# A change to a kernel

A Trainium2 kernel in raw Bass. Each change is traced through the code before it is run; then its result is given, and at the end why.

## The inputs

From the reference program:

~~~python
kernel_name = 'mk_adaln_d1_jaxref_r8_e971c3'
~~~

The reference program's inputs, by name, type and shape:

~~~text
L0_attn_x: float32 [1, 2048, 256]
L0_attn_w_qa: float32 [256, 96]
L0_attn_q_a_norm_w: float32 [96]
L0_attn_w_qb: float32 [96, 3072]
L0_attn_w_kva: float32 [256, 128]
L0_attn_kv_a_norm_w: float32 [64]
L0_attn_w_kvb: float32 [64, 4096]
L0_attn_w_o: float32 [2048, 256]
L0_ffn_w_gate: float32 [256, 8]
L0_ffn_wi_0: float32 [8, 256, 128]
L0_ffn_wi_1: float32 [8, 256, 128]
L0_ffn_wo: float32 [8, 128, 256]
L0_c: float32 [1, 256]
L0_wmod: float32 [256, 1536]
~~~

## The kernel

This version passes the check below. Parts that the changes do not touch are left out, as marked.

~~~python
import math
from contextlib import ExitStack
import numpy as np
import concourse.bass as bass
import concourse.mybir as mybir
F32 = mybir.dt.float32
F32R = mybir.dt.float32r
BF16 = mybir.dt.bfloat16
F16 = mybir.dt.float16
U32 = mybir.dt.uint32
ACT = mybir.ActivationFunctionType
ALU = mybir.AluOpType
AXX = mybir.AxisListType.X
P = 128
S, D = 2048, 256
H, QL, KVL = 16, 96, 64
DN, DR, DV = 128, 64, 128
E, M = 8, 128
NT = S // P
NP = H // 2
KD = D // P
BT = 4
NB = NT // BT
BW = BT * P
SCALE = 1.0 / math.sqrt(DN + DR)
LN_EPS, RMS_EPS = 1e-5, 1e-6
MASKED = -1.0e30
P_SHIFT = 10 * math.log(2.0)
NG = NT // BT
ITEMS = [(g + NG * j, h) for g in range(NG) for j in ((0, 1, 2, 3) if g % 2 else (3, 2, 1, 0)) for h in range(2)]
NI = len(ITEMS)
CHUNKS = []
FIRST = []
for _k, (_i, _h) in enumerate(ITEMS):
    FIRST.append(len(CHUNKS))
    for _c in range(_i // 4 + 1):
        CHUNKS.append((_k, _c, min(4, _i + 1 - 4 * _c)))
NC = len(CHUNKS)
FIRST.append(NC)
S_RING, P_RING, PT_RING, MX_RING = 5, 8, 5, 8
assert NC % S_RING == NC % P_RING == NC % PT_RING == NI % MX_RING == 0
CREDIT = 32
ROUNDS = range(2, NI + 2)
PREP = {2 * BT * c + (3 if c % 2 else 2): c for c in range(NG)}
PART_ROUNDS = (0, 1, 2)
ADD_ROUND = 3
PREP_READS = ({"v": 1, "a": 1}, {"v": 1, "a": 1}, {"v": 1})
def chunks_of(item):
    ahead, k = divmod(item, NI)
    return [ahead * NC + s for s in range(FIRST[k], FIRST[k + 1])]
def evac_on_vector(s):
    return s % 4 == 3
def low_on_vector(s):
    return s % 4 == 1
def prep_parts(r):
    return [(c, part) for start, c in PREP.items() for part, after in enumerate(PART_ROUNDS) if start + after == r]
def prep_sums(r):
    return [c for start, c in PREP.items() if start + ADD_ROUND == r]
USES = []
for _r in ROUNDS:
    USES += [("t", s) for s in chunks_of(_r - 1)] + [("q", c, part) for c, part in prep_parts(_r)]
NU = len(USES)
assert NU % 2 == 0
USE = {u: n for n, u in enumerate(USES)}
def use_of(s):
    turn, at = divmod(s - FIRST[1], NC)
    return turn * NU + USE["t", FIRST[1] + at]
def readers(u):
    if u[0] == "q":
        return PREP_READS[u[2]]
    return {"v" if evac_on_vector(u[1]) else "a": 1}
def reads(e, n):
    return sum(readers(u).get(e, 0) for u in USES[:n])
READS = {e: reads(e, NU) for e in "av"}
FIRST_READS = {e: sum(r.get(e, 0) for r in PREP_READS) for e in "av"}
BASE_READS = {e: CREDIT + FIRST_READS[e] + READS[e] - reads(e, NU - FIRST[1]) for e in "av"}
BASE_USES = CREDIT + len(PREP_READS) + FIRST[1]
def lows(e, n):
    return sum(low_on_vector(s) == (e == "v") for s in range(n))
LOWS = {e: lows(e, NC) for e in "vp"}
MANY = [s for s in range(NC) if ITEMS[CHUNKS[s][0]][0] >= 4]
def adaln_block_kernel(nc, x, w_qa, q_norm, w_qb, w_kva, kv_norm, w_kvb, w_o, w_gate, wi_0, wi_1, wo, c, wmod,
                       cos_t, sin_t, cos_k, sin_k, out):
    stack = ExitStack()
    def sb(scope, name, shape, dt=F32):
        return scope.enter_context(nc.sbuf_tensor(name, shape, dt))
    def sem(name):
        return stack.enter_context(nc.semaphore(name))
    with stack:
        bank = [stack.enter_context(nc.psum_tensor(f"bank{n}", [P, BW], F32)) for n in range(8)]
        lat = sb(stack, "lat", [P, NT, H * KVL])
        w_vo = sb(stack, "w_vo", [P, NP, D])
        rowsum = sb(stack, "rowsum", [P, NT, H + 2, 4])
        ident = sb(stack, "ident", [P, P])
        gates = sb(stack, "gates", [P, 2, D])
        modc = sb(stack, "modc", [P, 4, KD])
        neg_half = sb(stack, "neg_half", [P, 2 * BT])
        turnstile = sb(stack, "turnstile", [P, 1])
        attn = ExitStack()
        kt_a_hi = sb(attn, "kt_a_hi", [P, S], F32R)
        kt_a_lo = sb(attn, "kt_a_lo", [P, S], F32R)
        kt_b_hi = sb(attn, "kt_b_hi", [P, S], F32R)
        kt_b_lo = sb(attn, "kt_b_lo", [P, S], F32R)
        ql_hi = sb(attn, "ql_hi", [QL, NG, BT, P], F32R)
        ql_lo = sb(attn, "ql_lo", [QL, NG, BT, P], F32R)
        values = sb(attn, "values", [P, NT, 2 * KVL], F16)
        cos2 = sb(attn, "cos2", [P, S])
        sin2 = sb(attn, "sin2", [P, S])
        ident16 = sb(attn, "ident16", [P, P], BF16)
        mask16 = sb(attn, "mask16", [P, P], BF16)
        wq_dram = nc.dram_tensor("wq_parts", (2, NP + 1, QL, 3 * P), F32, kind="Internal").ap()
        prepare(nc, sb, sem, locals())
        attend(nc, sb, sem, locals())
        attn.close()
        experts(nc, sb, sem, locals())
def prepare(nc, sb, sem, k):
    bank, lat, ident, modc, gates, neg_half = k["bank"], k["lat"], k["ident"], k["modc"], k["gates"], k["neg_half"]
    turnstile = k["turnstile"]
    w_vo, wq_dram, values, ident16, mask16 = k["w_vo"], k["wq_dram"], k["values"], k["ident16"], k["mask16"]
    kt = [(k["kt_a_hi"], k["kt_a_lo"]), (k["kt_b_hi"], k["kt_b_lo"]), (k["ql_hi"], k["ql_lo"])]
    with ExitStack() as own:
        flat = lat[:, :, :].rearrange("p t n -> p (t n)")
        ends = np.cumsum([0, H * (DN + DR), H * (DN + DV), H * D, KD * 6 * D, NT * DR, NT * DR]).tolist()
        wqb, wkvb, wov, wm, ck, sk = (flat[:, a:b] for a, b in zip(ends[:-1], ends[1:]))
        wqb = wqb[0:QL].rearrange("p (h n) -> p h n", h=H)
        wkvb = wkvb[0:KVL].rearrange("p (h n) -> p h n", h=H)
        wov = wov.rearrange("p (h n) -> p h n", h=H)
        wm = wm.rearrange("p (k n) -> p k n", k=KD)
        ck = ck.rearrange("p (t n) -> p t n", t=NT)
        sk = sk.rearrange("p (t n) -> p t n", t=NT)
        xs = sb(own, "xs", [P, NT, D])
        wa = sb(own, "wa", [P, KD, QL + KVL + DR])
        qnw = sb(own, "qnw", [QL, 1])
        kvnw = sb(own, "kvnw", [KVL, 1])
        wqb_t = sb(own, "wqb_t", [P, H, QL])
        wk_t = sb(own, "wk_t", [P, H, KVL])
        wv_t = sb(own, "wv_t", [P, H, KVL])
        wq_hi = sb(own, "wq_hi", [QL, NP, 3 * P], F32R)
        wq_lo = sb(own, "wq_lo", [QL, NP, 3 * P], F32R)
        ccol = sb(own, "ccol", [P, KD])
        csilu = sb(own, "csilu", [P, KD])
        crep = sb(own, "crep", [P, KD, P])
        stats = sb(own, "stats", [P, BT, 6])
        mv = sb(own, "mv", [P, BT, 2])
        rstd = sb(own, "rstd", [P, BT])
        junk = sb(own, "junk", [P, BT, QL + KVL])
        ms = sb(own, "ms", [P, BT, 2])
        rms = sb(own, "rms", [P, BT, 2])
        gate_place, xn_place, ht_place = (w[:, :, :].rearrange("p h n -> p (h n)") for w in (wv_t, wqb_t, wk_t))
        sign = gate_place[:, 0:2 * D].rearrange("p (a n) -> p a n", a=2)
        size = gate_place[:, 2 * D:4 * D].rearrange("p (a n) -> p a n", a=2)
        xn = xn_place[:, 0:BT * D].rearrange("p (t n) -> p t n", t=BT)
        qn = xn_place[:, BT * D:BT * (D + QL)].rearrange("p (t n) -> p t n", t=BT)
        ht = ht_place.rearrange("p (k n) -> p k n", k=KD)
        n_kk = BT * (2 * KVL + DR)
        kk = gate_place[:, 0:n_kk].rearrange("p (t n) -> p t n", t=BT)
        krot = gate_place[:, n_kk:n_kk + BT * DR].rearrange("p (t n) -> p t n", t=BT)
        ld_mod, ld_x, ld_qb, ld_kvb = sem("ld_mod"), sem("ld_x"), sem("ld_qb"), sem("ld_kvb")
        ld_o, ld_a, ld_rope, consts, wq_out = sem("ld_o"), sem("ld_a"), sem("ld_rope"), sem("consts"), sem("wq_out")
        silu_c, crep_ok, mod_mm, mod_ok, gate_ok = (sem(n) for n in ("silu_c", "crep_ok", "mod_mm", "mod_ok", "gate_ok"))
        gate_in, gate_parts, wscaled, wt_mm = sem("gate_in"), sem("gate_parts"), sem("wscaled"), sem("wt_mm")
        wt_a, wt_v, abs_mm, wqh_ok, wql_ok = sem("wt_a"), sem("wt_v"), sem("abs_mm"), sem("wqh_ok"), sem("wql_ok")
        vo_mm, vo_ok = sem("vo_mm"), sem("vo_ok")
        st_ok, mv_ok, var_ok, rstd_ok, xn_ok, xt_mm = (sem(n) for n in ("st_ok", "mv_ok", "var_ok", "rstd_ok", "xn_ok", "xt_mm"))
        ht_ok, a_mm, ms_ok, mse_ok, rms_ok, kk_v, kk_ok, kk_mm, hi_ok, lo_ok, vh_ok, vl_ok = (
            sem(n) for n in ("ht_ok", "a_mm", "ms_ok", "mse_ok", "rms_ok", "kk_v", "kk_ok", "kk_mm", "hi_ok", "lo_ok", "vh_ok", "vl_ok"))
        groups = [("q", g) for g in range(4)] + [("k", g) for g in range(2)] + [("v", g) for g in range(2)]
        def group_out(kind, g):
            if kind == "q":
                return wqb_t[:, 4 * g:4 * g + 4, :], bank[g][:, :].rearrange("p (h n) -> p h n", h=4)[:, :, 0:QL]
            n = 4 + g if kind == "k" else 6 + g
            to = wk_t if kind == "k" else wv_t
            return to[:, 8 * g:8 * g + 8, :], bank[n][:, :].rearrange("p (h n) -> p h n", h=8)
        even, odd = (wqb.rearrange("p (g two) n -> p g two n", two=2)[:, :, :, DN:].rearrange(
            "p g two (i e) -> p g two i e", e=2)[:, :, :, :, e] for e in range(2))
        def pair_cols(w, at, e):
            return w[:, :, at:at + DR].rearrange("p g (i e) -> p g i e", e=2)[:, :, :, e]
        moves = []
        for at, hd in ((KVL, 0), (P, 1)):
            moves += [(at, 0, even[:, :, hd], 1.0), (at, 1, odd[:, :, hd], 1.0)]
        for at, hd in ((2 * P, 1), (2 * P + DR, 0)):
            moves += [(at, 0, odd[:, :, hd], -1.0), (at, 1, even[:, :, hd], 1.0)]
        def block_of(w, n, b):
            return w[:, :, bass.ds(b, 1), :].rearrange("p g a n -> p g (a n)") if n == 2 else w[:, bass.ds(b * BW, BW)]
        def product_of(n):
            return bank[0][0:QL, :].rearrange("p (g n) -> p g n", n=P) if n == 2 else bank[6 + n][:, :]
        def abs_view(w, g, hd):
            at = 0 if hd == 0 else P + DR
            return w[:, 4 * g:4 * g + 4, at:at + KVL], bank[g][0:QL, :].rearrange(
                "p (j two n) -> p j two n", two=2, n=KVL)[:, :, hd, :]
        with nc.Block() as block:
            @block.sync
            def _(sp):
                for kd in range(KD):
                    sp.dma_start(ccol[:, kd:kd + 1], k["c"][0, kd * P:kd * P + P].rearrange("(p a) -> p a", a=1)).then_inc(ld_mod, 16)
                sp.dma_start(wm, k["wmod"].rearrange("(k p) n -> p k n", p=P)).then_inc(ld_mod, 16)
                sp.dma_start(qnw[:, :], k["q_norm"].rearrange("(p a) -> p a", a=1)).then_inc(ld_qb, 16)
                sp.dma_start(wqb, k["w_qb"].rearrange("p (h n) -> p h n", h=H)).then_inc(ld_qb, 16)
                sp.dma_start(wa[:, :, 0:QL], k["w_qa"].rearrange("(k p) n -> p k n", p=P)).then_inc(ld_a, 16)
                sp.dma_start(wa[:, :, QL:], k["w_kva"].rearrange("(k p) n -> p k n", p=P)).then_inc(ld_a, 16)
                sp.dma_start(wov, k["w_o"].rearrange("(h p) n -> p h n", p=P)).then_inc(ld_o, 16)
                sp.wait_ge(wqh_ok, 4 + len(moves))
                sp.wait_ge(wql_ok, 4 + len(moves))
                for part, w in enumerate((wq_hi, wq_lo)):
                    raw = w[:, :, :].bitcast(F32)
                    sp.dma_start(wq_dram[part, 0:NP].rearrange("g p n -> p g n"), raw).then_inc(wq_out, 16)
                    sp.dma_start(wq_dram[part, NP:NP + 1].rearrange("g p n -> p g n"), raw[:, 0:1, :]).then_inc(wq_out, 16)
                sp.wait_ge(wq_out, 64)
            @block.gpsimd
            def _(pool):
                pool.memset(ident[:, :], 0.0).then_inc(consts, 1)
                pool.memset(ident16[:, :], 0.0).then_inc(consts, 1)
                pool.memset(mask16[:, :], 0.0).then_inc(consts, 1)
                pool.memset(neg_half[:, :], -0.5).then_inc(consts, 1)
                pool.wait_ge(consts, 4)
                for m in (ident, ident16):
                    pool.affine_select(out=m[:, :], in_=m[:, :], compare_op=ALU.not_equal, fill=1.0, base=0,
                                       pattern=[[-1, P]], channel_multiplier=1).then_inc(consts, 1)
                pool.affine_select(out=mask16[:, :], in_=mask16[:, :], compare_op=ALU.is_ge, fill=MASKED, base=0,
                                   pattern=[[-1, P]], channel_multiplier=1).then_inc(consts, 1)
                with pool.Fori(0, NB) as b:
                    pool.wait_ge(var_ok, b + 1)
                    pool.tensor_tensor(out=rstd[:, :], in0=rstd[:, :], in1=neg_half[:, 0:BT], op=ALU.pow).then_inc(rstd_ok, 1)
                    pool.wait_ge(mse_ok, b + 1)
                    pool.tensor_tensor(out=rms[:, :, :].rearrange("p t n -> p (t n)"),
                                       in0=rms[:, :, :].rearrange("p t n -> p (t n)"), in1=neg_half[:, :],
                                       op=ALU.pow).then_inc(rms_ok, 1)
                    pool.wait_ge(kk_v, b * 12 + 12)
                    pool.tensor_tensor(out=kk[:, :, KVL:KVL + DR], in0=kk[:, :, KVL:KVL + DR], in1=krot[:, :, :],
                                       op=ALU.add).then_inc(kk_ok, 1)
                    vb = values[:, bass.ds(b * BT, BT), :]
                    pool.tensor_copy(vb[:, :, 0:KVL], kk[:, :, 0:KVL]).then_inc(vh_ok, 1)
                    pool.wait_ge(vh_ok, b + 1)
                    pool.tensor_tensor(out=vb[:, :, KVL:], in0=kk[:, :, 0:KVL], in1=vb[:, :, 0:KVL],
                                       op=ALU.subtract).then_inc(vl_ok, 1)
            @block.scalar
            def _(act):
                act.dma_start(xs[:, :, :], k["x"].rearrange("a (t p) d -> p (a t) d", p=P)).then_inc(ld_x, 16)
                act.dma_start(kvnw[:, :], k["kv_norm"].rearrange("(p a) -> p a", a=1)).then_inc(ld_kvb, 16)
                act.dma_start(wkvb, k["w_kvb"].rearrange("p (h n) -> p h n", h=H)).then_inc(ld_kvb, 16)
                act.dma_start(ck[:, :, :], k["cos_k"].rearrange("(t p) n -> p t n", p=P)).then_inc(ld_rope, 16)
                act.dma_start(sk[:, :, :], k["sin_k"].rearrange("(t p) n -> p t n", p=P)).then_inc(ld_rope, 16)
                for half in range(2):
                    act.dma_start(k["cos2"][half * DR:half * DR + DR, :], k["cos_t"]).then_inc(ld_rope, 16)
                    act.dma_start(k["sin2"][half * DR:half * DR + DR, :], k["sin_t"]).then_inc(ld_rope, 16)
                act.wait_ge(ld_mod, 16 * (KD + 1))
                act.activation(csilu[:, :], ccol[:, :], ACT.Silu).then_inc(silu_c, 1)
                for n, (kind, g) in enumerate(groups):
                    if n % 2 == 0:
                        act.wait_ge(wt_mm, n + 1)
                        to, of = group_out(kind, g)
                        act.activation(to, of, ACT.Copy).then_inc(wt_a, 1)
                act.wait_ge(wscaled, 2)
                for at, e, of, sgn in moves:
                    act.activation(pair_cols(wq_hi, at, e), of, ACT.Copy, scale=sgn).then_inc(wqh_ok, 1)
                for g in range(2):
                    act.wait_ge(abs_mm, g + 1)
                    for hd in range(2):
                        to, of = abs_view(wq_hi, g, hd)
                        act.activation(to, of, ACT.Copy).then_inc(wqh_ok, 1)
                act.wait_ge(mod_ok, 2)
                with act.Fori(0, NB) as b:
                    for kd in range(KD):
                        act.wait_ge(xt_mm, b * KD + kd + 1)
                        act.activation(ht[:, kd, :], bank[kd][:, :], ACT.Identity, scale=modc[:, 1, kd:kd + 1],
                                       bias=modc[:, 0, kd:kd + 1]).then_inc(ht_ok, 1)
                    for t in range(BT):
                        act.wait_ge(a_mm, b * BT + t + 1)
                        of = bank[2 + t][:, :]
                        for n, (a, w) in enumerate(((0, QL), (QL, KVL))):
                            act.activation(junk[:, t, a:a + w], of[:, a:a + w], ACT.Square, scale=1.0 / math.sqrt(w),
                                           accum_out=ms[:, t, n:n + 1]).then_inc(ms_ok, 1)
                    for n, (hi, _) in enumerate(kt):
                        act.wait_ge(kk_mm, b * 3 + n + 1)
                        act.activation(block_of(hi, n, b), product_of(n), ACT.Copy).then_inc(hi_ok, 1)
# ... lines 276 to 333 left out
                    dve.wait_ge(rstd_ok, b + 1)
                    for t in range(BT):
                        dve.tensor_scalar(xn[:, t, :], xb[:, t, :], mv[:, t, 0:1], rstd[:, t:t + 1], ALU.subtract,
                                          ALU.mult).then_inc(xn_ok, 1)
                    dve.wait_ge(ms_ok, b * 2 * BT + 2 * BT)
                    dve.tensor_scalar(rms[:, :, :], ms[:, :, :], RMS_EPS, None, ALU.add).then_inc(mse_ok, 1)
                    dve.wait_ge(rms_ok, b + 1)
                    for t in range(BT):
                        of = bank[2 + t][:, :]
                        dve.tensor_scalar(qn[:, t, :], of[:, 0:QL], rms[:, t, 0:1], None, ALU.mult)
                        for at in (0, KVL + DR):
                            dve.tensor_scalar(kk[:, t, at:at + KVL], of[:, QL:QL + KVL], rms[:, t, 1:2], None, ALU.mult)
                        rope = of[:, QL + KVL:QL + KVL + DR]
                        ckt = ck[:, bass.ds(b * BT + t, 1), :].rearrange("p a n -> p (a n)")
                        skt = sk[:, bass.ds(b * BT + t, 1), :].rearrange("p a n -> p (a n)").rearrange("p (i e) -> p i e", e=2)
                        dve.tensor_tensor(out=kk[:, t, KVL:KVL + DR], in0=rope, in1=ckt, op=ALU.mult).then_inc(kk_v, 1)
                        swapped = rope.rearrange("p (i e) -> p i e", e=2)
                        to = krot[:, t, :].rearrange("p (i e) -> p i e", e=2)
                        for e in range(2):
                            dve.tensor_tensor(out=to[:, :, e], in0=swapped[:, :, 1 - e], in1=skt[:, :, e],
                                              op=ALU.mult).then_inc(kk_v, 1)
                    for n, (hi, lo) in enumerate(kt):
                        dve.wait_ge(hi_ok, b * 3 + n + 1)
                        dve.tensor_tensor(out=block_of(lo, n, b), in0=product_of(n), in1=block_of(hi, n, b).bitcast(F32),
                                          op=ALU.subtract).then_inc(lo_ok, 1)
            @block.tensor
            def _(pe):
                pe.wait_ge(ld_mod, 16 * (KD + 1))
                pe.wait_ge(silu_c, 1)
                for j, part in enumerate((0, 1, 3, 4)):
                    for kd in range(KD):
                        at = part * D + kd * P
                        for kk_ in range(KD):
                            last = pe.matmul(bank[0][:, j * KD + kd:j * KD + kd + 1], wm[:, kk_, at:at + P],
                                             csilu[:, kk_:kk_ + 1], start=(kk_ == 0), stop=(kk_ == KD - 1))
                last.then_inc(mod_mm, 1)
                pe.wait_ge(crep_ok, KD)
                for j, part in enumerate((2, 5)):
                    for kk_ in range(KD):
                        last = pe.matmul(bank[1][:, j * D:j * D + D], crep[:, kk_, :], wm[:, kk_, part * D:part * D + D],
                                         start=(kk_ == 0), stop=(kk_ == KD - 1))
                last.then_inc(mod_mm, 1)
                pe.wait_ge(consts, 7)
                pe.wait_ge(wscaled, 2)
                pe.wait_ge(mod_ok, 1)
                pe.wait_ge(gate_ok, 1)
                for kind, g in groups:
                    n, step, rows, of = {"q": (g, 4, QL, wqb), "k": (4 + g, 8, KVL, wkvb), "v": (6 + g, 8, KVL, wkvb)}[kind]
                    at = DN if kind == "v" else 0
                    for j in range(step):
                        last = pe.transpose(bank[n][:, j * (BW // step):j * (BW // step) + rows],
                                            of[:, step * g + j, at:at + P], ident[0:rows, 0:rows])
                    last.then_inc(wt_mm, 1)
                pe.wait_ge(wt_a, 4)
                pe.wait_ge(wt_v, 4)
                for g in range(2):
                    for j in range(8):
                        last = pe.matmul(bank[g][0:QL, j * KVL:j * KVL + KVL], wqb_t[:, 8 * g + j, :], wk_t[:, 8 * g + j, :],
                                         start=True, stop=True)
                    last.then_inc(abs_mm, 1)
                pe.wait_ge(ld_o, 16)
                for n in range(NP // 2):
                    for j in range(4):
                        h = 4 * n + j
                        last = pe.matmul(bank[2 + n][(h % 2) * KVL:(h % 2) * KVL + KVL, (j // 2) * D:(j // 2) * D + D],
                                         wv_t[:, h, :], wov[:, h, :], start=True, stop=True)
                    last.then_inc(vo_mm, 1)
                pe.wait_ge(wql_ok, 4 + len(moves))
                pe.wait_ge(vo_ok, NP // 2)
                pe.wait_ge(ld_a, 32)
                with pe.Fori(0, NB) as b:
                    pe.wait_ge(xn_ok, b * BT + BT)
                    for kd in range(KD):
                        for t in range(BT):
                            last = pe.transpose(bank[kd][:, t * P:t * P + P], xn[:, t, kd * P:kd * P + P], ident[:, :])
                        last.then_inc(xt_mm, 1)
                    pe.wait_ge(ht_ok, b * KD + KD)
                    for t in range(BT):
                        for kd in range(KD):
                            last = pe.matmul(bank[2 + t][:, 0:QL + KVL + DR], ht[:, kd, t * P:t * P + P], wa[:, kd, :],
                                             start=(kd == 0), stop=(kd == KD - 1))
                        last.then_inc(a_mm, 1)
                    pe.wait_ge(kk_ok, b + 1)
                    for n, at in enumerate((0, KVL)):
                        for t in range(BT):
                            last = pe.transpose(bank[6 + n][:, t * P:t * P + P], kk[:, t, at:at + P], ident[:, :])
                        last.then_inc(kk_mm, 1)
                    for t in range(BT):
                        last = pe.transpose(bank[0][0:QL, t * P:t * P + P], qn[:, t, :], ident[:, :])
                    last.then_inc(kk_mm, 1)
def attend(nc, sb, sem, k):
    bank, lat, rowsum, ident, wq_dram, values = k["bank"], k["lat"], k["rowsum"], k["ident"], k["wq_dram"], k["values"]
    cos2, sin2, ident16, mask16 = k["cos2"], k["sin2"], k["ident16"], k["mask16"]
    kt_hi, kt_lo = (k["kt_a_hi"], k["kt_b_hi"]), (k["kt_a_lo"], k["kt_b_lo"])
    ql = (k["ql_hi"], k["ql_lo"])
    BEFORE = len(PREP_READS) + FIRST[1]
    s_bank, t_bank, o_bank = bank[0:S_RING], bank[S_RING:S_RING + 2], bank[S_RING + 2]
    with ExitStack() as own:
        wq = [sb(own, f"wq_pair_{p}", [QL, 3 * P], F32R) for p in ("hi", "lo")]
        q_hi = sb(own, "q_hi", [P, 2, 2, BW], F32R)
        q_lo = sb(own, "q_lo", [P, 2, 2, BW], F32R)
        qf = sb(own, "qf", [P, 2, BW])
        qs = sb(own, "qs", [P, BW])
        probs = sb(own, "probs", [P, P_RING, BW])
        pt = sb(own, "pt", [P, PT_RING, BW])
        pt_lo = sb(own, "pt_lo", [P, PT_RING, BW], F16)
        mx = sb(own, "mx", [P, MX_RING, 4])
        nmx = sb(own, "nmx", [P, MX_RING])
        shift = sb(own, "shift", [P, MX_RING])
        wq_in = sem("wq_in")
        q_sum = sem("q_sum")
        q_hi_ok = sem("q_hi_ok")
        q_lo_ok = sem("q_lo_ok")
        sc_done = sem("sc_done")
        chunk_max = sem("chunk_max")
        row_max = sem("row_max")
        max_ok = sem("max_ok")
        exp_done = sem("exp_done")
        use_done = sem("use_done")
        bank_read = {e: sem(f"bank_read_{e}") for e in "av"}
        low_ok = {e: sem(f"low_ok_{e}") for e in "vp"}
        pv_done = sem("pv_done")
        sum_read = sem("sum_read")
        zeroed = sem("zeroed")
        def count(n, turn, per_turn):
            return n if turn is None else turn * per_turn + n
        def wait_read(eng, hp, n):
            for e, steps in readers(USES[n % NU]).items():
                before = reads(e, n % NU) - (READS[e] if n < 0 else 0)
                eng.wait_ge(bank_read[e], count(BASE_READS[e] + before + steps, hp, READS[e]))
        def bank_of(use):
            return t_bank[use % 2]
        def query_products(pe, g, part, use):
            w = [wq[p][:, part * P:part * P + P] for p in range(2)]
            x = [ql[p][:, g].rearrange("p t n -> p (t n)") for p in range(2)]
            for n, (a, b) in enumerate(((0, 0), (0, 1), (1, 0))):
                last = pe.matmul(bank_of(use)[:, :], w[a], x[b], start=(n == 0), stop=(n == 2))
            last.then_inc(use_done, 1)
        ROT, PLAIN = (slice(DR, P), slice(0, DR)), (slice(0, DR), slice(DR, P))
        def query_cosine(dve, g, part, use):
            at = slice(g * BW, g * BW + BW)
            if part < 2:
                rot = ROT[part]
                dve.tensor_tensor(out=qf[rot, part, :], in0=bank_of(use)[rot, :], in1=cos2[rot, at],
                                  op=ALU.mult).then_inc(bank_read["v"], 1)
            else:
                dve.tensor_tensor(out=qs[:, :], in0=bank_of(use)[:, :], in1=sin2[:, at], op=ALU.mult).then_inc(bank_read["v"], 1)
        def query_plain(act, part, use):
            act.activation(qf[PLAIN[part], part, :], bank_of(use)[PLAIN[part], :], ACT.Copy).then_inc(bank_read["a"], 1)
        def query_sum(dve, hd):
            dve.tensor_tensor(out=qf[ROT[hd], hd, :], in0=qf[ROT[hd], hd, :], in1=qs[ROT[hd], :], op=ALU.add).then_inc(q_sum, 1)
        def query_high(act, g, hd, n):
            act.wait_ge(q_sum, n * 2 + (hd + 1))
            act.activation(q_hi[:, g % 2, hd, :], qf[:, hd, :], ACT.Copy).then_inc(q_hi_ok, 1)
        def query_low(pool, g, hd, n):
            pool.wait_ge(q_hi_ok, n * 2 + (hd + 1))
            pool.tensor_tensor(out=q_lo[:, g % 2, hd, :], in0=qf[:, hd, :], in1=q_hi[:, g % 2, hd, :].bitcast(F32),
                               op=ALU.subtract).then_inc(q_lo_ok, 1)
        with nc.Block() as block:
            @block.sync
            def _(sp):
                for part in range(2):
                    sp.dma_start(wq[part][:, :].bitcast(F32), wq_dram[part, 0]).then_inc(wq_in, 16)
                with sp.Fori(0, NP) as hp:
                    sp.wait_ge(use_done, hp * NU + (BASE_USES + USE["q", NG - 2, 2] + 1))
                    for part in range(2):
                        sp.dma_start(wq[part][:, :].bitcast(F32),
                                     wq_dram[part, bass.ds(hp + 1, 1)].rearrange("g p n -> (g p) n")).then_inc(wq_in, 16)
                sp.wait_ge(wq_in, 32 * (NP + 1))
            @block.gpsimd
            def _(pool):
                pool.memset(rowsum[:, :, :, :], 0.0).then_inc(zeroed, 1)
                for hd in range(2):
                    query_low(pool, 0, hd, 0)
                def low_parts(hp, s):
                    wait_read(pool, hp, use_of(s))
                    n = CHUNKS[s % NC][2] * P
                    full = pt[:, s % PT_RING, 0:n]
                    pool.tensor_tensor(out=pt_lo[:, s % PT_RING, 0:n], in0=full, in1=cut(full),
                                       op=ALU.subtract).then_inc(low_ok["p"], 1)
                for s in chunks_of(0):
                    if not low_on_vector(s):
                        low_parts(None, s)
                with pool.Fori(0, NP) as hp:
                    for r in ROUNDS:
                        for c in prep_sums(r - 1):
                            for hd in range(2):
                                query_low(pool, (c + 1) % NG, hd, hp * NG + (c + 1))
                        for s in chunks_of(r - 1):
                            if not low_on_vector(s):
                                low_parts(hp, s)
            @block.scalar
            def _(act):
                act.sem_inc(exp_done, CREDIT)
                act.sem_inc(bank_read["a"], CREDIT)
                act.wait_ge(zeroed, 1)
                for part in range(2):
                    act.wait_ge(use_done, CREDIT + part + 1)
                    query_plain(act, part, part - BEFORE)
                for hd in range(2):
                    query_high(act, 0, hd, 0)
                def exponentials(hp, s):
                    item, c, n = CHUNKS[s % NC]
                    i, h = ITEMS[item]
                    ahead = s // NC
                    act.wait_ge(max_ok, count(ahead * NI + item + 1, hp, NI))
                    if not (hp is None and s < P_RING):
                        act.wait_ge(use_done, count(BASE_USES + use_of(s - P_RING) + 1, hp, NU))
                    act.activation(probs[:, s % P_RING, 0:n * P], s_bank[s % S_RING][:, 0:n * P], ACT.Exp,
                                   bias=shift[:, item % MX_RING:item % MX_RING + 1],
                                   accum_out=rowsum[:, i, h, c:c + 1] if hp is None else
                                   rowsum[:, i, bass.ds(hp * 2 + (2 * ahead + h), 1), c]).then_inc(exp_done, 1)
                def evacuate(hp, s):
                    u, n = use_of(s), CHUNKS[s % NC][2]
                    act.wait_ge(use_done, count(BASE_USES + u + 1, hp, NU))
                    act.wait_ge(pv_done, count(CREDIT + s - PT_RING + 1, hp, NC))
                    act.activation(pt[:, s % PT_RING, 0:n * P], bank_of(u)[:, 0:n * P], ACT.Copy).then_inc(bank_read["a"], 1)
                def round_of(hp, r):
                    moves = [s for s in chunks_of(r - 1) if r >= 1 and not evac_on_vector(s)]
                    for s in moves[:2]:
                        evacuate(hp, s)
                    moves = moves[2:]
                    for s in chunks_of(r):
                        exponentials(hp, s)
                        if moves:
                            evacuate(hp, moves.pop(0))
                    for s in moves:
                        evacuate(hp, s)
                for r in range(2):
                    round_of(None, r)
                with act.Fori(0, NP) as hp:
                    for r in ROUNDS:
                        round_of(hp, r)
                        for c, part in prep_parts(r):
                            if part < 2:
                                use = USE["q", c, part]
                                act.wait_ge(use_done, hp * NU + (BASE_USES + use + 1))
                                act.wait_ge(q_lo_ok, hp * (2 * NG) + (2 * (c + 1)))
                                query_plain(act, part, use)
                        for c in prep_sums(r):
                            for hd in range(2):
                                query_high(act, (c + 1) % NG, hd, hp * NG + (c + 1))
            @block.vector
            def _(dve):
                dve.sem_inc(bank_read["v"], CREDIT)
                dve.sem_inc(sum_read, 1)
                for part in range(3):
                    dve.wait_ge(use_done, CREDIT + part + 1)
                    query_cosine(dve, 0, part, part - BEFORE)
                for e in "va":
                    dve.wait_ge(bank_read[e], CREDIT + FIRST_READS[e])
                for hd in range(2):
                    query_sum(dve, hd)
                def maximum(hp, item):
                    slot, chunks = item % MX_RING, chunks_of(item)
                    for s in chunks:
                        _, c, n = CHUNKS[s % NC]
                        of = s_bank[s % S_RING][:, 0:n * P]
                        dve.wait_ge(sc_done, count(s + 1, hp, NC))
                        if len(chunks) > 1:
                            dve.tensor_reduce(out=mx[:, slot, c:c + 1], in_=of, axis=AXX, op=ALU.max).then_inc(chunk_max, 1)
                        else:
                            dve.tensor_reduce(out=nmx[:, slot:slot + 1], in_=of, axis=AXX, op=ALU.max,
                                              negate=True).then_inc(row_max, 1)
                    if len(chunks) > 1:
                        ahead, s = divmod(chunks[-1], NC)
                        dve.wait_ge(chunk_max, count((ahead * len(MANY) + MANY.index(s) + 1), hp, len(MANY)))
                        dve.tensor_reduce(out=nmx[:, slot:slot + 1], in_=mx[:, slot, 0:len(chunks)], axis=AXX, op=ALU.max,
                                          negate=True).then_inc(row_max, 1)
                    dve.wait_ge(row_max, count(item + 1, hp, NI))
                    dve.tensor_scalar(shift[:, slot:slot + 1], nmx[:, slot:slot + 1], P_SHIFT, None, ALU.add).then_inc(max_ok, 1)
                def move(hp, item):
                    for s in chunks_of(item):
                        u, n = use_of(s), CHUNKS[s % NC][2]
                        full = pt[:, s % PT_RING, 0:n * P]
                        if evac_on_vector(s):
                            dve.wait_ge(use_done, count(BASE_USES + u + 1, hp, NU))
                            dve.wait_ge(pv_done, count(CREDIT + s - PT_RING + 1, hp, NC))
                            dve.tensor_copy(full, bank_of(u)[:, 0:n * P]).then_inc(bank_read["v"], 1)
                        if low_on_vector(s):
                            wait_read(dve, hp, u)
                            dve.tensor_tensor(out=pt_lo[:, s % PT_RING, 0:n * P], in0=full, in1=cut(full),
                                              op=ALU.subtract).then_inc(low_ok["v"], 1)
                for r in range(2):
                    maximum(None, r)
                    if r == 1:
                        move(None, 0)
                with dve.Fori(0, NP) as hp:
                    for r in ROUNDS:
                        maximum(hp, r)
                        for c in prep_sums(r):
                            for hd in range(2):
                                for part in (hd, 2):
                                    wait_read(dve, hp, USE["q", c, part])
                                query_sum(dve, hd)
                        move(hp, r - 1)
                        i, h = ITEMS[r - 2]
                        dve.wait_ge(pv_done, hp * NC + (CREDIT + FIRST[r - 1]))
                        dve.tensor_reduce(out=lat[:, i, bass.ds(hp * (2 * KVL) + h * KVL, KVL)],
                                          in_=o_bank[:, 0:2 * KVL].rearrange("p (a n) -> p n a", a=2), axis=AXX,
                                          op=ALU.add).then_inc(sum_read, 1)
                        for c, part in prep_parts(r):
                            use = USE["q", c, part]
                            dve.wait_ge(q_lo_ok, hp * (2 * NG) + (2 * (c + 1)))
                            dve.wait_ge(use_done, hp * NU + (BASE_USES + use + 1))
                            query_cosine(dve, (c + 1) % NG, part, use)
            @block.tensor
            def _(pe):
                pe.sem_inc(use_done, CREDIT)
                pe.sem_inc(pv_done, CREDIT)
                pe.wait_ge(wq_in, 32)
                for part in range(3):
                    if part == 2:
                        for e in "av":
                            pe.wait_ge(bank_read[e], CREDIT + PREP_READS[0][e])
                    query_products(pe, 0, part, part - BEFORE)
                for e in "av":
                    pe.wait_ge(bank_read[e], CREDIT + FIRST_READS[e])
                def scores(hp, item):
                    i, h = ITEMS[item % NI]
                    g, ahead = i % NG, item // NI
                    tok = (i // NG) * P
                    q = [w[:, g % 2, h, tok:tok + P] for w in (q_hi, q_lo)]
                    if item % (2 * BT) == 0:
                        pe.wait_ge(q_lo_ok, count(2 * (NG * ahead + g + 1), hp, 2 * NG))
                    for s in chunks_of(item):
                        _, c, n = CHUNKS[s % NC]
                        to = s_bank[s % S_RING]
                        cols = max(n * P, 2 * P)
                        at = slice(c * BW, c * BW + cols)
                        keys = [kt_hi[h][:, at], kt_lo[h][:, at]]
                        diagonal = s == chunks_of(item)[-1]
                        pe.wait_ge(exp_done, count(CREDIT + s - S_RING + 1, hp, NC))
                        for m, (a, b) in enumerate(((0, 0), (0, 1), (1, 0))):
                            last = pe.matmul(to[:, 0:cols], q[a], keys[b], start=(m == 0), stop=(m == 2 and not diagonal))
                        if diagonal:
                            last = pe.matmul(to[:, (n - 1) * P:n * P], ident16[:, :], mask16[:, :], start=False, stop=True)
                        last.then_inc(sc_done, 1)
                def transpose(hp, s):
                    u, n = use_of(s), CHUNKS[s % NC][2]
                    pe.wait_ge(exp_done, count(CREDIT + s + 1, hp, NC))
                    if not (hp is None and s < 2):
                        wait_read(pe, hp, u - 2)
                    for j in range(n):
                        last = pe.transpose(bank_of(u)[:, j * P:j * P + P], probs[:, s % P_RING, j * P:j * P + P], ident[:, :])
                    last.then_inc(use_done, 1)
                def weigh(hp, s):
                    item, c, n = CHUNKS[s]
                    e = "v" if low_on_vector(s) else "p"
                    pe.wait_ge(low_ok[e], hp * LOWS[e] + lows(e, s + 1))
                    if s == FIRST[item]:
                        pe.wait_ge(sum_read, hp * NI + (item + 1))
                    for j in range(n):
                        key = 4 * c + j
                        high = cut(pt[:, s % PT_RING, j * P:j * P + P])
                        end = s == FIRST[item + 1] - 1 and j == n - 1
                        pe.matmul(o_bank[:, 0:2 * KVL], high, values[:, key, :], start=(c == 0 and j == 0), stop=False)
                        last = pe.matmul(o_bank[:, 0:KVL], pt_lo[:, s % PT_RING, j * P:j * P + P], values[:, key, 0:KVL],
                                         start=False, stop=end)
                    last.then_inc(pv_done, 1)
                scores(None, 0)
                scores(None, 1)
                for s in chunks_of(0):
                    transpose(None, s)
                with pe.Fori(0, NP) as hp:
                    for r in ROUNDS:
                        scores(hp, r)
                        new, old = chunks_of(r - 1), chunks_of(r - 2)
                        while new or old:
                            for s in new[:2]:
                                transpose(hp, s)
                            for s in old[:2]:
                                weigh(hp, s)
                            new, old = new[2:], old[2:]
                        for c, part in prep_parts(r):
                            if c == NG - 1 and part == 0:
                                pe.wait_ge(wq_in, hp * 32 + 64)
                            use = USE["q", c, part]
                            wait_read(pe, hp, use - 2)
                            query_products(pe, (c + 1) % NG, part, use)
def cut(a):
    return a.bitcast(BF16).rearrange("p (n e) -> p n e", e=2)[:, :, 1]
def experts(nc, sb, sem, k):
    bank, lat, rowsum, ident, gates = k["bank"], k["lat"], k["rowsum"], k["ident"], k["gates"]
# ... lines 718 to 754 left out
            def _(sp):
                sp.dma_start(xs[:, :, :], k["x"].rearrange("a (t p) d -> p (a t) d", p=P)).then_inc(q["x2_in"], 16)
                sp.dma_start(wg[:, :, :], k["w_gate"].rearrange("(k p) e -> p k e", p=P)).then_inc(q["wg_in"], 16)
                sp.dma_start(wo[:, :, :], k["wo"].rearrange("e p d -> p e d")).then_inc(q["wo_in"], 16)
                for n, w in enumerate(("wi_0", "wi_1")):
                    for kd in range(KD):
                        sp.dma_start(wi[n][:, kd], k[w].rearrange("e (k p) m -> k p e m", p=P)[kd]).then_inc(q["wi_in"], 16)
                rows = k["out"].rearrange("a (t p) d -> p (a t) d", p=P)
                with sp.Fori(0, NB) as b:
                    sp.wait_ge(q["down_read"], b * (BT * E) + BT * E)
                    sp.dma_start(rows[:, bass.ds(b * BT, BT), :], y[:, :, :]).then_inc(q["out_ok"], 16)
                sp.wait_ge(q["out_ok"], 16 * NB)
            @block.gpsimd
            def _(pool):
                pool.iota(places[:, :], pattern=[[1, E]], base=0, channel_multiplier=0).then_inc(q["place_i"], 1)
                pool.wait_ge(q["place_i"], 1)
                pool.tensor_copy(placesf[:, :], places[:, :]).then_inc(q["place_f"], 1)
                pool.wait_ge(q["wo_in"], 16)
                for e in range(E):
                    pool.tensor_tensor(out=wo[:, e, :], in0=wo[:, e, :], in1=gates[:, 1, :], op=ALU.mult).then_inc(q["wo_ok"], 1)
                with pool.Fori(0, NB) as b:
                    pool.wait_ge(q["var2_ok"], b + 1)
                    pool.tensor_tensor(out=rstd[:, :], in0=rstd[:, :], in1=neg_half[:, 0:BT], op=ALU.pow).then_inc(q["rstd2_ok"], 1)
            @block.scalar
            def _(act):
                with act.Fori(0, NB) as b:
                    for t in range(BT):
                        for half in range(2):
                            act.wait_ge(q["latt_mm"], b * 8 + (2 * t + half + 1))
                            if t >= 2:
                                act.wait_ge(q["att_mm"], b * BT + (t - 1))
                            act.activation(lat_t[:, t % 2, 4 * half:4 * half + 4, :],
                                           bank[half][:, :].rearrange("p (j n) -> p j n", n=P), ACT.Copy).then_inc(q["latt_ok"], 1)
                    for kd in range(KD):
                        act.wait_ge(q["xt2_mm"], b * KD + (kd + 1))
                        act.activation(ht[:, kd, :], bank[4 + kd][:, :], ACT.Identity, scale=modc[:, 3, kd:kd + 1],
                                       bias=modc[:, 2, kd:kd + 1]).then_inc(q["ht2_ok"], 1)
                    act.wait_ge(q["gap_ok"], b + 1)
                    act.activation(ratio[:, :], gap[:, :], ACT.Exp).then_inc(q["ratio_ok"], 1)
                    for e in range(E):
                        act.wait_ge(q["up_mm"], b * E + (e + 1))
                        if e >= 2:
                            act.wait_ge(q["inner_ok"], b * E + (e - 1))
                        act.activation(silu[:, e % 2, :], bank[(0, 6)[e % 2]][:, :], ACT.Silu).then_inc(q["silu_ok"], 1)
# ... lines 799 to 869 left out
            def _(pe):
                pe.wait_ge(q["wg_in"], 16)
                pe.wait_ge(q["wi_in"], 16 * 2 * KD)
                pe.wait_ge(q["wo_ok"], E)
                with pe.Fori(0, NB) as b:
                    def flip(t):
                        pe.wait_ge(q["latn_ok"], b * BT + (t + 1))
                        flat = lat_n[:, t % 2].rearrange("p h n -> p (h n)")
                        for half in range(2):
                            if t >= 1:
                                pe.wait_ge(q["latt_ok"], b * 8 + (2 * t - 1 + half))
                            for j in range(4):
                                at = (4 * half + j) * P
                                last = pe.transpose(bank[half][:, j * P:j * P + P], flat[:, at:at + P], ident[:, :])
                            last.then_inc(q["latt_mm"], 1)
                    def project(t):
                        pe.wait_ge(q["latt_ok"], b * 8 + (2 * t + 2))
                        if t >= 2:
                            pe.wait_ge(q["y_ok"], b * BT + (t - 1))
                        for g in range(NP):
                            last = pe.matmul(bank[2 + t % 2][:, 0:D], lat_t[:, t % 2, g, :], w_vo[:, g, :], start=(g == 0),
                                             stop=(g == NP - 1))
                        last.then_inc(q["att_mm"], 1)
                    for t in range(BT):
                        flip(t)
                        project(t)
                    pe.wait_ge(q["xn2_ok"], b * BT + BT)
                    for kd in range(KD):
                        for t in range(BT):
                            last = pe.transpose(bank[4 + kd][:, t * P:t * P + P], xn[:, t, kd * P:kd * P + P], ident[:, :])
                        last.then_inc(q["xt2_mm"], 1)
                    pe.wait_ge(q["ht2_ok"], b * KD + KD)
                    for t in range(BT):
                        for kd in range(KD):
                            last = pe.matmul(bank[3][:, t * E:t * E + E], ht[:, kd, t * P:t * P + P], wg[:, kd, :],
                                             start=(kd == 0), stop=(kd == KD - 1))
                    last.then_inc(q["lg_mm"], 1)
                    def up(e):
                        if e >= 2:
                            pe.wait_ge(q["inner_ok"], b * E + (e - 1))
                        for n in range(2):
                            for kd in range(KD):
                                last = pe.matmul(bank[((0, 6)[e % 2], (1, 7)[e % 2])[n]][:, :], wi[n][:, kd, e, :], ht[:, kd, :],
                                                 start=(kd == 0), stop=(kd == KD - 1))
                        last.then_inc(q["up_mm"], 1)
                    up(0)
                    for e in range(E):
                        if e + 1 < E:
                            up(e + 1)
                        pe.wait_ge(q["inner_ok"], b * E + (e + 1))
                        for t in range(BT):
                            if e >= 1:
                                pe.wait_ge(q["down_read"], b * (BT * E) + (BT * (e - 1) + t + 1))
                            else:
                                pe.wait_ge(q["lg_ok"], b + 1)
                            pe.matmul(bank[2 + t][:, 0:D], inner[:, e % 2, t * P:t * P + P], wo[:, e, :], start=True,
                                      stop=True).then_inc(q["down_mm"], 1)
NAMES = ["L0_attn_x", "L0_attn_w_qa", "L0_attn_q_a_norm_w", "L0_attn_w_qb", "L0_attn_w_kva", "L0_attn_kv_a_norm_w",
         "L0_attn_w_kvb", "L0_attn_w_o", "L0_ffn_w_gate", "L0_ffn_wi_0", "L0_ffn_wi_1", "L0_ffn_wo", "L0_c", "L0_wmod"]
def rotary_tables():
    inv = (np.float32(1.0) / np.float32(10000.0) ** (np.arange(0, DR, 2, dtype=np.float32) / np.float32(DR))).astype(np.float32)
    freqs = np.outer(np.arange(S, dtype=np.float32), inv).astype(np.float32)
    emb = np.concatenate((freqs, freqs), -1)
    return np.cos(emb).astype(np.float32), np.sin(emb).astype(np.float32)
def kernel(**inputs):
    import concourse.bacc as bacc
# ... lines 936 to 938 left out
    signs = np.where(np.arange(DR) % 2 == 0, np.float32(-1), np.float32(1))
    grouped = [np.ascontiguousarray(t.reshape(BT, NG, P, DR).transpose(3, 1, 0, 2).reshape(DR, S)) for t in (cos, sin)]
    tables = {"rope_cos_by_feature": grouped[0], "rope_sin_by_feature": grouped[1],
              "rope_cos_by_token": cos, "rope_sin_by_token": sin * signs}
    arrays = {f"in_{n}": np.ascontiguousarray(inputs[n]) for n in NAMES} | tables
    args = [nc.dram_tensor(n, a.shape, mybir.dt.from_np(a.dtype), kind="ExternalInput").ap() for n, a in arrays.items()]
    out = nc.dram_tensor("out_0", (1, S, D), F32, kind="ExternalOutput").ap()
    adaln_block_kernel(nc, *args, out)
    result = run_bass_kernel_spmd(nc, [arrays], core_ids=[0])
    return result.results[0]["out_0"]
~~~

## The check

Each version is built for the chip and then run in the instruction-level simulator with its race detector on. The run must end, and the outputs must be finite and agree with the reference within bounds. A version can fail by a data race, a semaphore race, a deadlock, NaN or inf, wrong values, a read of memory that it has not written, or a refusal by the build. The simulator fills memory that was never written with NaN and refuses most reads of bytes that still belong to an earlier tile.

## Change 1, to the kernel above

~~~diff
--- before.py
+++ after.py
@@ -49,9 +49,9 @@
     ahead, k = divmod(item, NI)
     return [ahead * NC + s for s in range(FIRST[k], FIRST[k + 1])]
 def evac_on_vector(s):
-    return s % 4 == 3
+    return s % 3 == 2
 def low_on_vector(s):
-    return s % 4 == 1
+    return s % 4 == 1 or ITEMS[CHUNKS[s % NC][0]][0] < 4
 def prep_parts(r):
     return [(c, part) for start, c in PREP.items() for part, after in enumerate(PART_ROUNDS) if start + after == r]
 def prep_sums(r):
@@ -516,12 +516,12 @@
                         low_parts(None, s)
                 with pool.Fori(0, NP) as hp:
                     for r in ROUNDS:
-                        for c in prep_sums(r - 1):
-                            for hd in range(2):
-                                query_low(pool, (c + 1) % NG, hd, hp * NG + (c + 1))
                         for s in chunks_of(r - 1):
                             if not low_on_vector(s):
                                 low_parts(hp, s)
+                        for c in prep_sums(r):
+                            for hd in range(2):
+                                query_low(pool, (c + 1) % NG, hd, hp * NG + (c + 1))
             @block.scalar
             def _(act):
                 act.sem_inc(exp_done, CREDIT)
~~~

### Trace

1. Hunks in order.
 - `evac_on_vector`: period 4 becomes period 3. It selects who copies `t_bank` to `pt`, and feeds `readers`, `READS`, `BASE_READS`, `wait_read`, and semaphores `bank_read_a`/`bank_read_v`.
 - `low_on_vector`: adds every chunk of an item with i < 4. It feeds `LOWS`, `lows`, `low_ok_v`/`low_ok_p`, and the writer of `pt_lo`.
 - gpsimd loop: `query_low` moves from the head of round r+1 to the tail of round r, touching `q_hi_ok`, `q_lo_ok`, `q_lo` and `qf`.

2. Constants. NG = 4. Each g has two heads of 1+2+3+4 chunks, giving 20, so NC = 80 and NI = 32. `ITEMS[0]` is (12, 0), with chunks 0..3, so `FIRST[1]` = 4. `USES` runs over items 1..32, so its "t" entries are s = 4..83. Twelve "q" entries make NU = 92, which is even, so the asserts hold. `PREP` is {2:0, 11:1, 18:2, 27:3}. The last part falls in round 29, so the last four uses are t80..t83.

3. Does the new evac rule repeat with NC? 80 % 4 = 0, but 80 % 3 = 2. For s = 0..3 the rule gives a, a, v, a. For s = 80..83 it gives v, a, a, v. The prologue copies with s = 0..3, but `use_of(s)` for these gives -4..-1, and `wait_read` looks up `USES[n % NU]`, which is t80..t83. The accounting and the real copies therefore disagree, so the values are needed.

4. Base values. `FIRST_READS` is v = 3, a = 2. `BASE_READS["v"]` = 32+3+2 = 37 and `BASE_READS["a"]` = 32+2+2 = 36. The real counts before any prologue copy are v = 35 and a = 34. After all four copies they would be v = 36 and a = 37.

5. PE prologue: `transpose(None, s)` for s = 0..3. Chunks 0 and 1 skip `wait_read` through `hp is None and s < 2`. Chunk 2 has u = -2 and calls `wait_read(pe, None, -4)`. Entry t80 reads on "v", before = -2, steps = 1, so the wait is `bank_read_v` >= 37-2+1 = 36. The actual count is 35.

6. Who can raise v to 36? Vector runs `maximum(None,0)`, `maximum(None,1)`, then `move(None,0)`. Chunk 0 gives it no work. Chunk 1 is only a low part. Chunk 2 is its first copy: it waits `use_done` >= `BASE_USES` + (-2) + 1, which only the transpose of chunk 2 reaches. PE holds that transpose for v >= 36, and v reaches 36 only through this copy. The cycle is closed. The loop's `query_cosine` increments come later on the vector queue and cannot break it.

7. Can vector fail to arrive there? Chunk 1's low part calls `wait_read(dve, None, -3)`: entry t81 reads on "a", before = -2 (t81 and t82), so the wait is a >= 36-2+1 = 35. Scalar's copy of chunk 0 gives 35, so vector passes and reaches the blocked copy.

8. That same wait is too weak. The low part reads `pt` slot 1, which scalar's copy of chunk 1 writes, and that copy is what raises a to 36. A wait for 35 orders only chunk 0's copy. So this read of `pt[:, 1]` and its writer are unordered. Depending on timing, it may read the slot before the write, or after it without an ordering edge. If the detector stops at once, this could be reported before the hang.

9. Pool in the prologue: `low_parts(None, 0)` also asks v >= 36 and stalls with the others. Scalar copies chunks 0 and 1, runs the exponential of chunk 4, then needs `use_done` for chunk 3. All engines drain into the cycle.

10. `low_on_vector`: 80 % 4 = 0 and the item test uses `s % NC`, so s and s+80 agree. `weigh` uses s < 80 with `lows(e, s + 1)`, and the producers use the same predicate: prologue chunks 0..3, then 4..83 each turn. That hunk keeps its counts.

11. Pool order: `query_low` in round r waits for `q_hi_ok`, which scalar raises in round r after `round_of`. The low parts of round r are issued before it, and sums fall in rounds 5, 14, 21 and 30, all inside `ROUNDS`. Values `n * 2 + (hd + 1)` are unchanged. No cycle arises from the move.

12. Weighing: the period-3 rule breaks `bank_read` accounting across the 80-chunk wrap. PE waiting for v = 36 before transpose 2, against vector waiting for transpose 2 before giving 36, is independent of timing. The unordered read of `pt` slot 1 is the competing first report. The certain outcome is a hang in the attention prologue, so deadlock is forecast, with a data race as the nearest alternative.

Verdict before the run: it deadlocks (chance of passing: 2 in 100).

### Result

The version failed with a data race.

~~~text
RaceCondition: Single-core race (core 0)
READ(pt) without proper synchronization with prior op WRITE(pt) which is Activation instruction #88, but this READ is only synchronized with Activation instructions through #87.
Prior Instruction I-1020 : ACT Activation wait:S[pv_done]>=29 out=[dt.float32@pt_set+512:[[2560, 128], [1, 512]]] in=[dt.float32@bank6_set:[[512, 128], [1, 512]], 0, 1, 0] func=ActivationFunctionType.Copy  update:S[bank_read_a]++1
Current Instruction I-2409 : DVE TensorTensor wait:S[bank_read_a]>=35 out=[dt.float16@pt_lo_set+512:[[2560, 128], [1, 512]]] in=[dt.float32@pt_set+512:[[2560, 128], [1, 512]], dt.bfloat16@pt_set+1025:[[5120, 128], [2, 512]]] op=AluOpType.subtract  update:S[low_ok_v]++1
~~~

## Trying a fix

Step 8 found this read, resting on step 3: Activation #88 is the copy of chunk 1 into `pt` slot 1, while DVE waits for `bank_read_a` >= 35, reached by #87, chunk 0. The predicate must give s and s + 80 the same reader.

~~~diff
--- before.py
+++ after.py
@@ -50,5 +50,5 @@
     return [ahead * NC + s for s in range(FIRST[k], FIRST[k + 1])]
 def evac_on_vector(s):
-    return s % 3 == 2
+    return s % NC % 3 == 2
 def low_on_vector(s):
     return s % 4 == 1 or ITEMS[CHUNKS[s % NC][0]][0] < 4
~~~

Chunks 0..3 and 80..83 now both read a, a, v, a. The bases become 37 for "a" and 36 for "v", so the vector low part of chunk 1 waits for 36, and transpose 2 waits for chunk 0's copy, not its own. That closes race and cycle together. `NU`, the low counts and buffer sizes stay. The remaining risk is a hidden fault in the new interleaving or in the moved `query_low`; tracing their waits shows no cycle. Chance of passing: 90 in 100.

The patched version passed the check.

The run confirms that `s % NC % 3 == 2` gives the copies and their accounting one reader; the patched version was not run on a chip. It cures the fault and adds no wait. It gives up only the strict period at the wrap, where scalar copies chunks 78 to 81 in a row. The new `low_on_vector` and the moved `query_low` stay, but no run tested either alone.

## Why change 1 failed

The deciding rule comes from the code: an owner looked up modulo the turn, as in `USES[n % NU]`, must equal the owner that really increments. Before the change `s % 4 == 3` met it, since 80 % 4 = 0.

By the code a chip would be harmed (not run): vector may read slot 1 before it is written, and the prologue then hangs on `bank_read_v`.

The trace in hindsight. Step 12 went wrong in ranking "The certain outcome is a hang" above the `pt` read. Steps 3 to 8 hold on recount where they give the counts and the cycle, and step 8 even has the reported pair and the value 35.

Step 8's "Depending on timing" was taken to make the report uncertain. The edge is missing on every schedule, and the message objects to the ordering: "only synchronized with Activation instructions through #87".

The order was printed too. In `move(None, 0)` vector issues chunk 1's low part before chunk 2's blocked copy, and step 7 shows its wait is met after chunk 0's copy. The read therefore always executes, while a hang shows only once every engine has stopped.

The patched version lacks the hang as well: transpose 2 there waits for a >= 37-3+1 = 35.

To carry over. When a rule that assigns work to engines feeds semaphore counts taken modulo a turn, check that it repeats with that turn (80 % 3 is 2). If it yields both a too-weak wait and a cycle, see whether both accesses of the weakly guarded pair execute before the engines stall, since the detector can then report it first.
